# A change to a kernel

A Trainium2 kernel in raw Bass. Each change is traced through the code before it is run; then its result is given, and at the end why.

## The inputs

From the reference program:

~~~python
kernel_name = 'mk_vit_tower_d2_tok_img768_r4_dcd939'
~~~

The reference program's inputs, by name, type and shape:

~~~text
x: float32 [8, 3, 128, 128]
L0_tok_W: float32 [192, 768]
L0_tok_b: float32 [192]
L0_attn_w_inp: float32 [1, 192, 576]
L0_attn_b_inp: float32 [576]
L0_attn_w_out: float32 [1, 192, 192]
L0_attn_b_out: float32 [192]
L0_attn_omega: float32 [16, 16]
L0_ffn_Wg: float32 [192, 4]
L0_ffn_bg: float32 [4]
L0_ffn_Wge: float32 [4, 192, 8]
L0_ffn_bge: float32 [4, 8]
L0_ffn_W1: float32 [32, 192, 768]
L0_ffn_b1: float32 [32, 768]
L0_ffn_W2: float32 [32, 768, 192]
L0_ffn_b2: float32 [32, 192]
L1_attn_Wq: float32 [192, 192]
L1_attn_bq: float32 [192]
L1_attn_Wk: float32 [192, 192]
L1_attn_bk: float32 [192]
L1_attn_Wv: float32 [192, 192]
L1_attn_bv: float32 [192]
L1_attn_Wo: float32 [192, 192]
L1_attn_bo: float32 [192]
L1_ffn_gate_weight: float32 [8, 192]
L1_ffn_gate_bias: float32 [8]
L1_ffn_w1: float32 [8, 128, 192]
L1_ffn_w2: float32 [8, 192, 128]
L1_ffn_w3: float32 [8, 128, 192]
L1_ffn_sw1: float32 [128, 192]
L1_ffn_sw2: float32 [192, 128]
L1_ffn_sw3: float32 [128, 192]
~~~

## The kernel

This version passes the check below. Parts that the changes do not touch are left out, as marked.

~~~python
import math
from contextlib import ExitStack, nullcontext
import numpy as np
import concourse.bass as bass
from concourse import mybir
F32 = mybir.dt.float32
I32 = mybir.dt.int32
U32 = mybir.dt.uint32
F16 = mybir.dt.float16
ALU = mybir.AluOpType
ACT = mybir.ActivationFunctionType
X = mybir.AxisListType.X
P = 128
NIMG, NCH, IMG, PATCH = 8, 3, 128, 16
SIDE = IMG // PATCH
SEQ = SIDE * SIDE
TOK = NIMG * SEQ
NT = TOK // P
IPT = P // SEQ
D = 192
DA, DB = P, D - P
PD = NCH * PATCH * PATCH
KP = PD // P
H, HD = 12, 16
HPAD = 32
HG = P // HPAD
HB = H // HG
NPAIR = H // 2
VW = HD + 1
LN_EPS = 1e-5
RFM_EPS = 1e-6
G, EG = 4, 8
NE = G * EG
HID = 768
KH = HID // P
PICKS = 4
NOV = (TOK * PICKS) // P - 1
XW = D + DB
RING = 4
STEPS = 8
ROUNDS = NE // STEPS
OV_ROUNDS = -(-NOV // STEPS)
OVPAD = (OV_ROUNDS + 1) * STEPS
# ... lines 44 to 46 left out
N1 = E1 + 1
BIG = 1.0e30
BANK = 512
# ... lines 50 to 57 stand in the diff
def shape_constants():
    c = np.zeros((P, NCONST), np.float32)
    def put(name, a):
        c[:, CONST[name][0]:CONST[name][1]] = a
# ... lines 62 to 68 stand in the diff
    ang = pos.astype(np.float32)[:, None] * freq[None, :]
# ... lines 70 to 76 stand in the diff
    put("index", np.arange(NOV)[None, :])
    put("row", row[:, None])
    put("token", row[:, None] + P * np.arange(NT)[None, :] - TOK)
    put("y_row", row[:, None] + P * np.arange(NT)[None, :] - PICKS * TOK)
# ... lines 81 to 86 stand in the diff
    out[:, 0], out[0:DB, 1] = w[0:DA], w[DA:D]
    if twice:
        out[DB:P, 1] = w[DA:D]
    return out
def rows_of(v):
    return np.broadcast_to(v[None, :], (P, v.shape[0]))
def by_parity(v):
    return np.repeat(v.reshape(NPAIR, 2, HD).transpose(1, 0, 2).reshape(2, D // 2), SEQ, axis=0)
def packed(*parts):
    return np.ascontiguousarray(np.concatenate([np.asarray(a, np.float32).reshape(a.shape[0], -1) for a in parts], axis=1))
def laid_out(i):
    a = {}
    x = i["x"].reshape(NIMG, NCH, SIDE, PATCH, SIDE, PATCH).transpose(1, 3, 5, 0, 2, 4).reshape(KP, P, NT, P)
    a["patches"] = packed(x.transpose(1, 2, 0, 3))
    a["tok_w"] = packed(i["L0_tok_W"].T.reshape(KP, P, D).transpose(1, 0, 2))
# ... lines 102 to 110 stand in the diff
    b1T[:, :, 0:NE] = i["L0_ffn_b1"].reshape(NE, KH, P).transpose(2, 1, 0)
    wge = i["L0_ffn_Wge"].transpose(1, 0, 2).reshape(D, NE)
    a["route_in"] = packed(columns(np.concatenate([i["L0_ffn_Wg"], wge], axis=1), True), rows_of(i["L0_ffn_bg"]), rows_of(i["L0_ffn_bge"].reshape(NE)), b1T,
# ... lines 114 to 124 left out
def vit_tower(nc, dram, consts, out, dbg=None):
    es = ExitStack()
    with es:
        def sb(name, shape, dt=F32):
            return es.enter_context(nc.sbuf_tensor(name, shape, dt))
        def sem(name):
            return es.enter_context(nc.semaphore(name))
# ... lines 132 to 134 left out
        def const(name, rows=P, cols=None):
            a, b = CONST[name]
            return cst[0:rows, a:(b if cols is None else a + cols)]
# ... lines 138 to 142 left out
        def views(tile, *shapes):
            out, at = [], 0
            for shape in shapes:
                n = math.prod(shape)
                v = tile[:, at:at + n]
# ... lines 148 to 165 stand in the diff
        mv = sb("mv", [P, NT, 2])
# ... lines 167 to 176 stand in the diff
        turned = sb("turned", [P, NT, 2 * D])
        probs = sb("probs", [P, NT, H, SEQ])
        probsT = sb("probsT", [P, NT, NPAIR, P])
        patchesT = probsT[:, :, :, :].rearrange("p t j n -> p t (j n)").rearrange("p t (k n) -> p t k n", k=KP)
        rowmax = sb("rowmax", [P, NT, H])
        v_bd = sb("v_bd", [P, NIMG, NPAIR, 2 * VW])
        rden = sb("rden", [P, NT, H])
        att = sb("att", [P, NT, XW])
        attT = sb("attT", [P, NT, 2, P])
# ... lines 186 to 209 left out
        pick_g, pick_e = sb("pick_g", [P, 2, NT, G]), sb("pick_e", [P, 2, NT, NE])
        pick_gates = sb("pick_gates", [P, PICKS, NT, G])
        pick_w = sb("pick_w", [P, PICKS * NT])
# ... lines 213 to 219 stand in the diff
        hidden = turned[:, :, :].rearrange("p t n -> p (t n)").rearrange("p (b c n) -> p b c n", b=2, c=KH)
        after_probs = probs[:, :, :, :].rearrange("p t h k -> p (t h k)")
        y_back = qk_padT[:, :, :, :].rearrange("p t j n -> p t (j n)").rearrange("p t (k d) -> p t k d", k=PICKS)
# ... lines 223 to 227 left out
        silu = after_probs[:, 0:2 * TOK].rearrange("p (b n) -> p b n", b=2)
        gated = after_probs[:, 2 * TOK:4 * TOK].rearrange("p (b n) -> p b n", b=2)
        ps = es.enter_context(nc.psum_tensor("ps", [P, 8, BANK], F32))
        x_in_dma = [sem(f"x_in_dma{t}") for t in range(NT)]
        wtok_dma, const_dma, attn0_rows_dma, attn0_dma, attn1_dma = sem("wtok_dma"), sem("const_dma"), sem("attn0_rows_dma"), sem("attn0_dma"), sem("attn1_dma")
        pads_zeroed = sem("pads_zeroed")
        embed_mm = sem("embed_mm")
# ... lines 235 to 244 stand in the diff
        probsT_mm, probsT_sb = sem("probsT_mm"), sem("probsT_sb")
        att_mm, att_ready, attT_mm, attT_sb, proj_mm = sem("att_mm"), sem("att_ready"), sem("attT_mm"), sem("attT_sb"), sem("proj_mm")
        route_dma, xn_dma = sem("route_dma"), sem("xn_dma")
        logits_mm, chosen_ready, counts_mm, count_col_mm = sem("logits_mm"), sem("chosen_ready"), sem("counts_mm"), sem("count_col_mm")
        tables_ready, onehot_ready, ids_mm, ids_sb = sem("tables_ready"), sem("onehot_ready"), sem("ids_mm"), sem("ids_sb")
        pool_may = sem("pool_may")
        gates_centred, gates_exp, comb_ready = sem("gates_centred"), sem("gates_exp"), sem("comb_ready")
        extra_col_ready, extra_at_mm, ov_onehot_ready, ov_mm, tile_info_ready = (
            sem("extra_col_ready"), sem("extra_at_mm"), sem("ov_onehot_ready"), sem("ov_mm"), sem("tile_info_ready"))
        b1T_sb = sem("b1T_sb")
        combT_mm, combT_sb, b2_mm, b2_added = sem("combT_mm"), sem("combT_sb"), sem("b2_mm"), sem("b2_added")
        w_dma, x_dma, y_dma = ([sem(f"{n}{u}") for u in range(RING)] for n in ("w_dma", "x_dma", "y_dma"))
        rowsT_mm, rowsT_sb, up_mm, gelu_done, down_mm, y_ready = (
            sem("rowsT_mm"), sem("rowsT_sb"), sem("up_mm"), sem("gelu_done"), sem("down_mm"), sem("y_ready"))
        y_back_dma = [sem(f"y_back_dma{t}") for t in range(NT)]
        ffn_dma = sem("ffn_dma")
        qk_biased, rope_cos_part = sem("qk_biased"), sem("rope_cos_part")
# ... lines 262 to 265 left out
        ident = const("ident")
# ... lines 267 to 292 left out
        def _(sp):
# ... lines 294 to 314 left out
            for u in range(RING):
                sp.wait_ge(y_dma[u], 16 * ((tiles + (NE + RING - 1 - u)) // RING))
# ... lines 317 to 322 left out
        @block.gpsimd
        def _(pool):
# ... lines 325 to 334 stand in the diff
            pool.wait_ge(attn0_rows_dma, 16)
            for a in range(2):
                if a == 1:
# ... lines 338 to 340 left out
                    h_round = 0
                for t in range(NT):
# ... lines 343 to 351 stand in the diff
                        if not (first and u < RING):
                            pool.wait_ge(rowsT_mm, tile - RING + 1)
                        pool.sem_inc(pool_may, 1)
                        pool.indirect_dma_start(out=x_rows[:, x_u, :], out_offset=None, in_=xn_rows,
                                                in_offset=bass.IndirectOffsetOnAxis(ap=row_ids[:, u % STEPS, 0:1], axis=0),
                                                bounds_check=TOK - 1, oob_is_err=False).then_inc(x_dma[x_u], 16)
                    def send(i, ov_round, first, tiles):
                        for u in range(STEPS):
                            with where_tile(pool, tiles, ov_round, u):
                                with where_tile(pool, tiles, ov_round, u + IDS_AHEAD):
                                    gather(i, u + IDS_AHEAD)
                                pool.wait_ge(y_ready, i * STEPS + u + 1)
                                pool.sem_inc(pool_may, 1)
                                pool.indirect_dma_start(out=y_picks, out_offset=bass.IndirectOffsetOnAxis(ap=row_ids[:, u, 1:2], axis=0),
                                                        in_=y_rows[:, u % RING, :], in_offset=None,
                                                        bounds_check=PICKS * TOK - 1, oob_is_err=False).then_inc(y_dma[u % RING], 16)
                    pool.wait_ge(xn_dma, 16)
                    for u in range(IDS_AHEAD):
                        gather(0, u, True)
                    rounds(pool, send)
                else:
                    for t in range(NT):
                        pool.wait_ge(qk_biased, t + 1)
                        pool.tensor_tensor(fexp[:, t].rearrange("p h f -> p (h f)").rearrange("p (m n) -> p m n", m=2),
                                           turned[:, t].rearrange("p (m n) -> p m n", m=2),
                                           const("rope_cos").unsqueeze(1).to_broadcast([P, 2, D]), ALU.mult).then_inc(rope_cos_part, 1)
        @block.scalar
        def _(act):
# ... lines 380 to 382 left out
            def turned_tokens(r):
                act.wait_ge(moments, (r + 1) * NT)
# ... lines 385 to 416 stand in the diff
            act.activation(gates[:, 1, :], gates[:, 1, :], ACT.Exp).then_inc(gates_exp, 1)
            def gelus(i, ov_round, first, tiles):
                for u in range(STEPS):
                    tile = i * STEPS + u
                    if first and u == 1:
                        act.wait_ge(ov_mm, 1)
                        act.copy(b1T[:, :, NE:NE + NOV], ps[:, 7, 256:256 + KH * NOV].rearrange("p (c e) -> p c e", c=KH)).then_inc(b1T_sb, 1)
                        act.copy(tile_expert[0:1, 0:NOV], ps[0:1, 7, 384:384 + NOV]).then_inc(tile_info_ready, 1)
                    with where_tile(act, tiles, ov_round, u):
                        act.wait_ge(up_mm, tile + 1)
                        for c in range(KH):
                            last = act.activation(hidden[:, u % 2, c, :], ps[:, 2 + 2 * (u % 2) + c // 3, (c % 3) * P:(c % 3 + 1) * P], ACT.Gelu,
                                                  bias=b1T[:, c, bass.ds(tile, 1)])
# ... lines 430 to 451 left out
        def _(pe):
            pe.wait_ge(wtok_dma, 16)
            for t in range(NT):
                pe.wait_ge(x_in_dma[t], 16)
                for k in range(KP):
# ... lines 457 to 481 stand in the diff
                    if TURN_BANK[a][t] in TURN_BANK[a][:t]:
# ... lines 483 to 492 stand in the diff
                    if t == 1:
                        pe.wait_ge(qk_padT_sb, NT * a + NT)
                        pe.wait_ge(v_sb, 4 * (a + 1))
                    if t >= 2:
                        pe.wait_ge(scores_read, NT * a + t - 1)
                    for i in range(HG):
                        for j in range(HB):
                            for b in range(IPT):
                                rows, cols = slice(i * HPAD, i * HPAD + HD), slice(b * SEQ, (b + 1) * SEQ)
                                last = nc.tensor.matmul(ps[b * SEQ:(b + 1) * SEQ, 4 * (t % 2) + i, j * SEQ:(j + 1) * SEQ],
                                                        qk_padT[rows, t, j, cols], qk_padT[rows, t, HB + j, cols], start=True, stop=True)
                    last.then_inc(scores_mm, 1)
                for t in range(NT):
                    pe.wait_ge(scores_read, NT * a + (3 if t < 2 else 4))
                    if a == 1:
                        pe.wait_ge(probs_exp, t + 1)
                    for j in range(NPAIR):
                        last = nc.tensor.transpose(ps[:, 2 * t + j // 3, (j % 3) * P:(j % 3 + 1) * P],
                                                   probs[:, t, 2 * j:2 * j + 2, :].rearrange("p h k -> p (h k)"), ident)
# ... lines 512 to 550 stand in the diff
                pe.wait_ge(xnT_sb, NT + t + 1)
                nc.tensor.matmul(ps[:, t, 0:G + NE], xnT[:, 0, t * P:(t + 1) * P], wroute[:, 0, :], start=True, stop=False)
            for t in range(NT):
                rows = slice(t % 2 * DB, (t % 2 + 1) * DB)
# ... lines 555 to 558 left out
            nc.tensor.matmul(seen[:, 0:NT], const("before"), chosen[:, :, :], start=True, stop=False)
            nc.tensor.matmul(seen[:, NT], const("ones"), chosen[:, NT - 1, :], start=False, stop=False)
            for later in range(1, NT + 1):
                n = min(NT + 1 - later, NT - 1)
                last = nc.tensor.matmul(seen[:, later:later + n], const("ones"), chosen[:, 0:n, :], start=False, stop=(later == NT))
            last.then_inc(counts_mm, 1)
            for t in range(NT):
                last = nc.tensor.matmul(ps[0:NE, 6, 0:1], chosen[:, t, :], const("ones", P, 1), start=(t == 0), stop=(t == NT - 1))
# ... lines 567 to 582 left out
            def up_in(i, u):
# ... lines 584 to 590 left out
                for c in range(KH // 2):
                    for half in range(2):
                        rows = slice(half * DB, (half + 1) * DB)
# ... lines 594 to 609 left out
                            nc.tensor.matmul(ps[0:1, 7, 384:384 + NOV], const("row", NE), ov_onehot[:, :], start=True, stop=True).then_inc(ov_mm, 1)
# ... lines 611 to 628 left out
            nc.tensor.matmul(ps[0:NE, 6, 1:2], const("before", NE, NE), extra_col[:, :], start=True, stop=True).then_inc(extra_at_mm, 1)
# ... lines 630 to 658 left out
            for t in range(NT):
                rows = slice(t % 2 * DB, (t % 2 + 1) * DB)
                last = nc.tensor.matmul(gate_out(t), xnT[rows, 1, t * P:(t + 1) * P], gate_wT[rows, 1, :], start=False, stop=True, skip_group_check=True)
            last.then_inc(gate_mm, 1)
            def up1(n, u, first=False):
# ... lines 664 to 668 left out
                for m in range(2):
                    rows = slice(m * DB, (m + 1) * DB)
# ... lines 671 to 693 left out
        def _(dve):
            steps = [0]
            def step(ins):
                steps[0] += 1
                ins.then_inc(dve_step, 1)
                return steps[0]
            def after(n):
                dve.wait_ge(dve_step, n)
            def layer_norm(r):
                dve.wait_ge(deviation, r + 1)
                after(step(dve.reciprocal(rstd[:, :, 0], rstd[:, :, 0])))
                for t in range(NT):
                    dve.tensor_scalar(xn[:, t, 0:D], h[:, t], mv[:, t, 0:1], rstd[:, t], ALU.subtract, ALU.mult)
                    dve.tensor_scalar(xn[:, t, D:XW], h[:, t, DA:D], mv[:, t, 0:1], rstd[:, t], ALU.subtract, ALU.mult).then_inc(xn_ready, 1)
            def token_moments(r, t):
                dve.wait_ge(h_ready, r * NT + t + 1)
                after(step(dve.bn_stats(stats[:, t], h[:, t])))
                dve.bn_aggr(mv[:, t], stats[:, t]).then_inc(moments, 1)
            def values_out(a):
                for g in range(2):
                    dve.wait_ge(v_mm, 2 * a + g + 1)
                    for q in range(2):
# ... lines 716 to 734 stand in the diff
                    if a == 0:
                        after(step(dve.tensor_scalar(rden[:, t], o[:, :, HD], RFM_EPS * HD, None, ALU.add)))
                        after(step(dve.reciprocal(rden[:, t], rden[:, t])))
                    else:
                        after(step(dve.reciprocal(rden[:, t], o[:, :, HD])))
                    dve.tensor_tensor(att[:, t, 0:D].rearrange("p (h c) -> p h c", c=HD), o[:, :, 0:HD],
                                      rden[:, t].unsqueeze(2).to_broadcast([P, H, HD]), ALU.mult).then_inc(att_ready, 1)
                for t in range(NT):
                    dve.wait_ge(proj_mm, NT * a + t + 1)
                    dve.wait_ge(hb_ready, NT * a + t + 1)
                    dve.tensor_tensor(h[:, t], ps[:, 2 * t, 0:D], hb[:, t], ALU.add).then_inc(h_ready, 1)
# ... lines 746 to 753 stand in the diff
                token_moments(0, t)
# ... lines 755 to 771 stand in the diff
            lg = ps[:, 0:NT, 0:G + NE]
            step(dve.tensor_tensor(ggl[:, :, :], lg[:, :, 0:G], broute[:, 0:G].unsqueeze(1).to_broadcast([P, NT, G]), ALU.add))
            after(step(dve.tensor_tensor(gel[:, :, :].rearrange("p (t g) e -> p t (g e)", t=NT), lg[:, :, G:G + NE],
                                         broute[:, G:G + NE].unsqueeze(1).to_broadcast([P, NT, NE]), ALU.add)))
            def top2(jobs):
                def each(ins):
                    after([step(ins(*job)) for job in jobs][-1])
                for r in range(2):
                    src = (lambda v, rest: rest) if r else (lambda v, rest: v)
# ... lines 781 to 811 left out
            count, place = ps[:, 7, NT * NE:(NT + 1) * NE], ps[:, 7, 0:NT * NE].rearrange("p (t e) -> p t e", t=NT)
# ... lines 813 to 831 left out
                dve.tensor_tensor(row_ids[:, step_ % STEPS, :], ps[:, step_ % 2, 2 * P:2 * P + 2], const("no_row"), ALU.add).then_inc(ids_sb, 1)
# ... lines 833 to 851 left out
            after(step(dve.tensor_tensor_scan(extra_sum[:, :], const("ones", P, 1 + NE), extra[:, :], 0.0, ALU.mult, ALU.add)))
# ... lines 853 to 859 left out
            after(step(dve.tensor_scalar(ov_from[:, :], const("index", NE), extra_at[:, 0:1], None, ALU.is_ge)))
            dve.scalar_tensor_tensor(out=ov_onehot[:, :], in0=const("index", NE), scalar=extra_end[:, 0:1], in1=ov_from[:, :],
                                     op0=ALU.is_lt, op1=ALU.mult).then_inc(ov_onehot_ready, 1)
# ... lines 863 to 965 left out
            def add_expert(n, u):
                dve.wait_ge(down1_mm, n + 1)
                dve.wait_ge(summed, n)
                for t in range(NT):
                    ins = dve.scalar_tensor_tensor(out=h[:, t], in0=ps[:, 6 - 2 * u + t // 2, (t % 2) * D:(t % 2 + 1) * D],
                                                   scalar=cw[:, t, bass.ds(n - 1, 1)], in1=h[:, t], op0=ALU.mult, op1=ALU.add)
                ins.then_inc(summed, 1)
# ... lines 973 to 976 left out
            for g in range(2):
                hg = h[:, 2 * g:2 * g + 2, :]
                ins = dve.tensor_tensor(hg, ps[:, 6 + g, 0:2 * D].rearrange("p (t d) -> p t d", t=2), hg, ALU.add)
            ins.then_inc(summed, 1)
            gate_product(2, 0)
            add_expert(1, 1)
            with dve.Fori(1, N1 // 2) as i:
                gate_product(2 * i + 1, 1)
                add_expert(2 * i, 0)
                gate_product(2 * i + 2, 0)
# ... lines 987 to 993 stand in the diff
    from concourse.bass_utils import run_bass_kernel_spmd
    nc = bacc.Bacc("TRN2", target_bir_lowering=False, num_devices=1)
# ... lines 996 to 1002 left out
~~~

## The check

Each version is built for the chip and then run in the instruction-level simulator with its race detector on. The run must end, and the outputs must be finite and agree with the reference within bounds. A version can fail by a data race, a semaphore race, a deadlock, NaN or inf, wrong values, a read of memory that it has not written, or a refusal by the build. The simulator fills memory that was never written with NaN and refuses most reads of bytes that still belong to an earlier tile.

## Change 1, to the kernel above

~~~diff
--- before.py
+++ after.py
@@ -50,8 +50,8 @@
 CONST = {}
 _at = 0
 for _name, _w in (("ident", P), ("causal", SEQ), ("future", SEQ), ("rope_cos", D), ("rope_sin", D),
-                  ("before", P), ("headblock", P // HD), ("earlier", EG), ("place", P),
-                  ("ones", P), ("index", NOV), ("row", 1), ("token", NT), ("y_row", NT), ("no_row", 2), ("ov_first", OVPAD), ("ln_eps", 1)):
+                  ("before", P), ("earlier", EG), ("place", P),
+                  ("ones", P), ("index", NOV), ("row", 1), ("token", NT), ("y_row", NT), ("no_row", 2), ("ov_first", OVPAD), ("ln_eps", 1), ("rfm_eps", 1)):
     CONST[_name] = (_at, _at + _w)
     _at += _w
 NCONST = _at
@@ -62,7 +62,7 @@
     row = np.arange(P)
     pos = row % SEQ
     put("ident", np.eye(P))
-    put("causal", np.arange(SEQ)[None, :] <= pos[:, None])
+    put("causal", np.arange(SEQ)[None, :] >= pos[:, None])
     put("future", -BIG * (np.arange(SEQ)[None, :] > pos[:, None]))
     half = D // 2
     freq = (1.0 / (np.float32(10000.0) ** (np.arange(half, dtype=np.float32) * np.float32(2.0) / np.float32(D)))).astype(np.float32)
@@ -70,7 +70,6 @@
     put("rope_cos", np.repeat(np.cos(ang), 2, axis=1))
     put("rope_sin", np.stack([-np.sin(ang), np.sin(ang)], axis=2).reshape(P, D))
     put("before", row[:, None] < row[None, :])
-    put("headblock", (row[:, None] // HD == np.arange(P // HD)[None, :]) * float(HD) ** -0.25)
     put("earlier", EG - np.arange(EG)[None, :])
     put("place", 1 + np.arange(P)[None, :])
     put("ones", 1.0)
@@ -81,6 +80,7 @@
     put("no_row", np.array([TOK, PICKS * TOK])[None, :])
     put("ov_first", P * np.arange(OVPAD)[None, :])
     put("ln_eps", LN_EPS)
+    put("rfm_eps", RFM_EPS)
     return c
 def columns(w, twice=False):
     out = np.zeros((P, 2, w.shape[1]), np.float32)
@@ -102,9 +102,12 @@
     omega = np.zeros((P // HD, HD, P // HD, HD), np.float32)
     for n in range(P // HD):
         omega[n, :, n, :] = i["L0_attn_omega"].T
-    a["attn0_rows"] = packed(rows_of(i["L0_tok_b"]), i["L0_attn_b_inp"][0:2 * D].reshape(3, P).T, by_parity(i["L0_attn_b_inp"][2 * D:]),
-                             rows_of(i["L0_attn_b_out"]), omega.reshape(P, P))
-    a["attn0_w"] = packed(columns(i["L0_attn_w_inp"][0], True), columns(i["L0_attn_w_out"][0]))
+    a["attn0_rows"] = packed(rows_of(i["L0_tok_b"]), omega.reshape(P, P), rows_of(i["L0_attn_b_out"]))
+    w, b = i["L0_attn_w_inp"][0], i["L0_attn_b_inp"]
+    with_b = np.concatenate([w, b[None, :]])
+    wv = columns(w[:, 2 * D:])
+    wv[DB, 1] = b[2 * D:]
+    a["attn0_w"] = packed(with_b[:, 0:2 * D].T.reshape(3, P, D + 1).transpose(1, 0, 2), wv, columns(i["L0_attn_w_out"][0]))
     a["attn1_in"] = packed(columns(np.concatenate([i["L1_attn_Wq"], i["L1_attn_Wk"], i["L1_attn_Wv"]], axis=1), True), columns(i["L1_attn_Wo"]),
                            rows_of(i["L1_attn_bq"]), rows_of(i["L1_attn_bk"]), by_parity(i["L1_attn_bv"]), rows_of(i["L1_attn_bo"]))
     b1T = np.zeros((P, KH, NE + OVPAD), np.float32)
@@ -148,18 +151,19 @@
                 out.append(v.rearrange("p (a b) -> p a b", a=shape[0]) if len(shape) == 2 else v)
                 at += n
             return out
-        attn0_rows = sb("attn0_rows", [P, 2 * D + 3 + D // 2 + P])
-        attn0_w = sb("attn0_w", [P, 8 * D])
+        attn0_rows = sb("attn0_rows", [P, 2 * D + P])
+        attn0_w = sb("attn0_w", [P, 3 * (D + 1) + 4 * D])
         attn1_in = sb("attn1_in", [P, 8 * D + 3 * D + D // 2])
         route_in = sb("route_in", [P, 3 * (G + NE) + KH * (NE + OVPAD) + 3 * E1])
         expert_rows = sb("expert_rows", [NE, HID + D])
-        btok, bqk0, bv0, bo0, omega_raw = views(attn0_rows, (D,), (3,), (D // 2,), (D,), (P,))
-        wqkv0, wo0 = views(attn0_w, (2, 3 * D), (2, D))
+        btok, omega_raw, bo0 = views(attn0_rows, (D,), (P,), (D,))
+        wqkT0, wv0, wo0 = views(attn0_w, (3, D + 1), (2, D), (2, D))
         wqkv1, wo1, bqk1, bv1, bo1 = views(attn1_in, (2, 3 * D), (2, D), (2 * D,), (D // 2,), (D,))
         wroute, broute, b1T, gate_wT, gate_b = views(route_in, (2, G + NE), (G + NE,), (KH, NE + OVPAD), (2, E1), (E1,))
         b1_rows, b2_rows = expert_rows[:, 0:HID], expert_rows[:, HID:HID + D]
-        bv, wo, bo = [bv0, bv1], [wo0, wo1], [bo0, bo1]
-        omega_bd = sb("omega_bd", [P, P])
+        wo, bo = [wo0, wo1], [bo0, bo1]
+        omega_bd = sb("omega_bd", [P, P + P // HD])
+        w_feat = sb("w_feat", [P, 2, 2 * D + 2 * H])
         h = sb("h", [P, NT, D])
         hb = sb("hb", [P, NT, D])
         stats = sb("stats", [P, NT, 6])
@@ -167,10 +171,8 @@
         rstd = sb("rstd", [P, NT, 1])
         xn = sb("xn", [P, NT, XW])
         xnT = sb("xnT", [P, 2, TOK])
-        qkT0 = sb("qkT0", [P, 3, TOK])
         qk_pad = sb("qk_pad", [P, NT, 2 * H, HPAD])
         qk_padT = sb("qk_padT", [P, NT, 2 * HB, P])
-        fsum = sb("fsum", [P, NT, 2 * H])
         foff = sb("foff", [P, NT, 2 * H])
         fmax = sb("fmax", [P, NT, 1])
         fexp = sb("fexp", [P, NT, 2 * H, HD])
@@ -213,7 +215,7 @@
         expert_w = sb("expert_w", [P, RING, HID + HID // 2 + KH * D])
         w1, w1_tail = expert_w[:, :, 0:HID], expert_w[:, :, HID:HID + HID // 2]
         w2 = expert_w[:, :, HID + HID // 2:].rearrange("p u (c d) -> p u c d", c=KH)
-        x_rows = qkT0[:, :, :].rearrange("p c n -> p (c n)")[:, 0:RING * XW].rearrange("p (u n) -> p u n", u=RING)
+        x_rows = sb("x_rows", [P, RING, XW])
         after_exp = fexp[:, :, :, :].rearrange("p t h f -> p (t h f)")
         x_rowsT = after_exp[:, 0:4 * P].rearrange("p (b c n) -> p b c n", b=2, c=2)
         y_rows = after_exp[:, 4 * P:4 * P + RING * D].rearrange("p (u n) -> p u n", u=RING)
@@ -235,10 +237,10 @@
         h_ready, hb_ready = sem("h_ready"), sem("hb_ready")
         moments, deviation = sem("moments"), sem("deviation")
         xn_ready, xnT_mm, xnT_sb = sem("xn_ready"), sem("xnT_mm"), sem("xnT_sb")
-        omega_sb = sem("omega_sb")
-        qkT0_mm, qkT0_sb = sem("qkT0_mm"), sem("qkT0_sb")
+        omega_step, omega_sb = sem("omega_step"), sem("omega_sb")
+        w_feat_mm, w_feat_sb = sem("w_feat_mm"), sem("w_feat_sb")
         v_mm, v_sb = sem("v_mm"), sem("v_sb")
-        qk_mm, feat_centred, feat_exp, qk_pad_ready = sem("qk_mm"), sem("feat_centred"), sem("feat_exp"), sem("qk_pad_ready")
+        qk_mm, feat_centred, qk_pad_ready = sem("qk_mm"), sem("feat_centred"), sem("qk_pad_ready")
         rope_sum = sem("rope_sum")
         qk_padT_mm, qk_padT_sb = sem("qk_padT_mm"), sem("qk_padT_sb")
         scores_mm, scores_read, centred, probs_exp = sem("scores_mm"), sem("scores_read"), sem("centred"), sem("probs_exp")
@@ -325,10 +327,12 @@
             pool.memset(qk_pad[:, :, :, HD:HPAD], 0.0).then_inc(pads_zeroed, 1)
             pool.memset(v_bd[:, :, :, :], 0.0).then_inc(pads_zeroed, 1)
             pool.memset(att[:, :, D:XW], 0.0).then_inc(pads_zeroed, 1)
-            pool.wait_ge(pads_zeroed, 3)
+            pool.memset(xn[:, :, D + 1:XW], 0.0).then_inc(pads_zeroed, 1)
+            pool.memset(xn[:, :, D:D + 1], 1.0).then_inc(pads_zeroed, 1)
+            pool.wait_ge(pads_zeroed, 5)
             for par in range(2):
                 pool.memset(v_bd[par * SEQ:(par + 1) * SEQ, :, :, par * VW + HD:par * VW + HD + 1], 1.0).then_inc(pads_zeroed, 1)
-            pool.wait_ge(pads_zeroed, 5)
+            pool.wait_ge(pads_zeroed, PADS)
             pool.wait_ge(const_dma, 16)
             pool.tensor_copy(place16[:, :], const("place")).then_inc(tables_ready, 1)
             pool.tensor_copy(row_codes[:, :, :, 0], const("token").unsqueeze(2).to_broadcast([P, NT, NE])).then_inc(tables_ready, 1)
@@ -343,9 +347,6 @@
                     pool.wait_ge(h_ready, h_round * NT + t + 1)
                     pool.tensor_tensor(hb[:, t], h[:, t], bo[a][:, :], ALU.add).then_inc(hb_ready, 1)
                 if a == 0:
-                    for t in range(NT):
-                        pool.wait_ge(feat_exp, t + 1)
-                        pool.tensor_scalar(qk_pad[:, t, :, 0:HD], fexp[:, t], RFM_EPS, 1.0, ALU.add, ALU.mult).then_inc(qk_pad_ready, 1)
                     def gather(i, u, first=False):
                         tile, x_u = i * STEPS + u, u % RING
                         pool.wait_ge(ids_sb, tile + 1)
@@ -385,32 +386,56 @@
                 act.activation(rstd[:, :, 0], mv[:, :, 1], ACT.Sqrt, bias=const("ln_eps")).then_inc(deviation, 1)
                 for t in range(NT):
                     act.wait_ge(xnT_mm, r * NT + t + 1)
-                    act.copy(xnT[:, :, t * P:(t + 1) * P], ps[:, 2 * t + 1, 0:2 * P].rearrange("p (c n) -> p c n", c=2)).then_inc(xnT_sb, 1)
+                    act.copy(xnT[:, :, t * P:(t + 1) * P], ps[:, TOKENS_BANK[r > 0][t], 0:2 * P].rearrange("p (c n) -> p c n", c=2)).then_inc(xnT_sb, 1)
+            act.wait_ge(w_feat_mm, 1)
+            for c, rows in ((0, slice(0, P)), (1, slice(0, DB + 1))):
+                w = ps[rows, 4 + c, 0:3 * (P + P // HD)].rearrange("p (b n) -> p b n", b=3)
+                act.copy(w_feat[rows, c, 0:2 * D].rearrange("p (b n) -> p b n", b=3), w[:, :, 0:P]).then_inc(w_feat_sb, 1)
+                act.copy(w_feat[rows, c, 2 * D:].rearrange("p (b n) -> p b n", b=3), w[:, :, P:]).then_inc(w_feat_sb, 1)
             turned_tokens(0)
-            act.wait_ge(attn0_rows_dma, 16)
-            for c in range(3):
-                act.wait_ge(qkT0_mm, c + 1)
-                act.activation(qkT0[:, c, :], ps[:, c, :], ACT.Identity, bias=bqk0[:, c:c + 1]).then_inc(qkT0_sb, 1)
-            for t in range(NT):
+            def features(t):
                 act.wait_ge(feat_centred, t + 1)
-                act.activation(fexp[:, t].rearrange("p h f -> p (h f)"), turned[:, t], ACT.Exp).then_inc(feat_exp, 1)
+                act.activation(qk_pad[:, t, :, 0:HD], turned[:, t].rearrange("p (h f) -> p h f", f=HD), ACT.Exp).then_inc(qk_pad_ready, 1)
+            def features_turned(t):
+                act.wait_ge(qk_padT_mm, t + 1)
+                bank = TURN_BANK[0][t]
+                act.activation(qk_padT[:, t].rearrange("p (b j) n -> p b (j n)", b=2), ps[:, bank:bank + 2, 0:HB * P], ACT.Identity,
+                               bias=const("rfm_eps")).then_inc(qk_padT_sb, 1)
+            def values_out(a):
+                for g in range(2):
+                    act.wait_ge(v_mm, 2 * a + g + 1)
+                    for q in range(2):
+                        rows = slice(q * SEQ, (q + 1) * SEQ)
+                        act.copy(v_bd[rows, 4 * g:4 * g + 4, :, q * VW:q * VW + HD],
+                                 ps[rows, 6 + g, 0:2 * D].rearrange("p (b j d) -> p b j d", b=4, d=HD)).then_inc(v_sb, 1)
+            def attention_out(a):
+                for t in range(NT):
+                    act.wait_ge(attT_mm, NT * a + t + 1)
+                    act.copy(attT[:, t], ps[:, 2 * t + 1, 0:2 * P].rearrange("p (c n) -> p c n", c=2)).then_inc(attT_sb, 1)
+            act.wait_ge(pads_zeroed, PADS)
+            features(0)
+            features(1)
+            values_out(0)
+            features_turned(0)
+            features(2)
+            features_turned(1)
+            features(3)
+            features_turned(2)
+            features_turned(3)
+            attention_out(0)
             def attention(a):
                 for t in range(NT):
                     act.wait_ge(qk_padT_mm, NT * a + t + 1)
                     bank = TURN_BANK[a][t]
                     act.copy(qk_padT[:, t].rearrange("p (b j) n -> p b (j n)", b=2), ps[:, bank:bank + 2, 0:HB * P]).then_inc(qk_padT_sb, 1)
-                if a == 1:
-                    for t in range(NT):
-                        act.wait_ge(centred, t + 1)
-                        act.activation(probs[:, t].rearrange("p h k -> p (h k)"), probs[:, t].rearrange("p h k -> p (h k)"),
-                                       ACT.Exp, scale=float(HD) ** -0.5).then_inc(probs_exp, 1)
-                for t in range(NT):
-                    act.wait_ge(probsT_mm, NT * a + t + 1)
+                for t in range(NT):
+                    act.wait_ge(centred, t + 1)
+                    act.activation(probs[:, t].rearrange("p h k -> p (h k)"), probs[:, t].rearrange("p h k -> p (h k)"),
+                                   ACT.Exp, scale=float(HD) ** -0.5).then_inc(probs_exp, 1)
+                for t in range(NT):
+                    act.wait_ge(probsT_mm, t + 1)
                     act.copy(probsT[:, t].rearrange("p (b j) n -> p b (j n)", b=2), ps[:, 2 * t:2 * t + 2, 0:NPAIR // 2 * P]).then_inc(probsT_sb, 1)
-                for t in range(NT):
-                    act.wait_ge(attT_mm, NT * a + t + 1)
-                    act.copy(attT[:, t], ps[:, 2 * t + 1, 0:2 * P].rearrange("p (c n) -> p c n", c=2)).then_inc(attT_sb, 1)
-            attention(0)
+                attention_out(a)
             turned_tokens(1)
             act.wait_ge(route_dma, 32)
             act.wait_ge(gates_centred, 1)
@@ -457,25 +482,104 @@
                     last = nc.tensor.matmul(ps[:, t, 0:D], patchesT[:, t, k, :], wtokT[:, k, :],
                                             start=(k == 0), stop=(k == KP - 1))
                 last.then_inc(embed_mm, 1)
+            pe.wait_ge(attn0_dma, 16)
+            pe.wait_ge(omega_sb, 2)
+            for c, cols in ((0, slice(0, P)), (1, slice(P, D + 1))):
+                for b in range(3):
+                    last = nc.tensor.matmul(ps[0:cols.stop - cols.start, 4 + c, b * (P + P // HD):(b + 1) * (P + P // HD)],
+                                            wqkT0[:, b, cols], omega_bd[:, :], start=True, stop=True)
+            last.then_inc(w_feat_mm, 1)
             def turn_tokens(r):
                 for t in range(NT):
                     pe.wait_ge(xn_ready, r * NT + t + 1)
                     for c in range(2):
-                        last = nc.tensor.transpose(ps[:, 2 * t + 1, c * P:(c + 1) * P], xn[:, t, c * P:(c + 1) * P], ident)
+                        last = nc.tensor.transpose(ps[:, TOKENS_BANK[r > 0][t], c * P:(c + 1) * P], xn[:, t, c * P:(c + 1) * P], ident)
                     last.then_inc(xnT_mm, 1)
+            v_bank = {0: 6, 1: 7}
+            def values_dst(b, q):
+                return ps[q * SEQ:(q + 1) * SEQ, v_bank[b // 4], (b % 4) * (D // 2):(b % 4 + 1) * (D // 2)]
+            def values_main(w):
+                for b in range(NIMG):
+                    for q in range(2):
+                        nc.tensor.matmul(values_dst(b, q), xnT[:, 0, b * SEQ:(b + 1) * SEQ], w[:, 0, q], start=(b % 4 == 0), stop=False, skip_group_check=True)
+            def values_with_bias_row(wv):
+                w = wv.rearrange("p c (j q d) -> p c q j d", q=2, d=HD)
+                values_main(w)
+                rows = slice(0, DB + 1)
+                for b in range(NIMG):
+                    for q in range(2):
+                        last = nc.tensor.matmul(values_dst(b, q), xnT[rows, 1, b * SEQ:(b + 1) * SEQ], w[rows, 1, q], start=False, stop=True, skip_group_check=True)
+                last.then_inc(v_mm, 2)
             def values(wv):
                 w = wv.rearrange("p c (j q d) -> p c q j d", q=2, d=HD)
-                def dst(b, q):
-                    return ps[q * SEQ:(q + 1) * SEQ, 6 + b // 4, (b % 4) * (D // 2):(b % 4 + 1) * (D // 2)]
-                for b in range(NIMG):
-                    for q in range(2):
-                        nc.tensor.matmul(dst(b, q), xnT[:, 0, b * SEQ:(b + 1) * SEQ], w[:, 0, q], start=(b % 4 == 0), stop=False, skip_group_check=True)
+                values_main(w)
                 for k in range(NIMG // 2):
                     for b in (k, k + 4):
                         rows = slice(b // 4 * DB, (b // 4 + 1) * DB)
                         for q in range(2):
-                            last = nc.tensor.matmul(dst(b, q), xnT[rows, 1, b * SEQ:(b + 1) * SEQ], w[rows, 1, q], start=False, stop=True, skip_group_check=True)
+                            last = nc.tensor.matmul(values_dst(b, q), xnT[rows, 1, b * SEQ:(b + 1) * SEQ], w[rows, 1, q], start=False, stop=True, skip_group_check=True)
                 last.then_inc(v_mm, 2)
+            def attention_out(a):
+                for t in range(NT):
+                    pe.wait_ge(att_ready, NT * a + t + 1)
+                    for c in range(2):
+                        last = nc.tensor.transpose(ps[:, 2 * t + 1, c * P:(c + 1) * P], att[:, t, c * P:(c + 1) * P], ident)
+                    last.then_inc(attT_mm, 1)
+                for t in range(NT):
+                    pe.wait_ge(attT_sb, NT * a + t + 1)
+                    for c in range(2):
+                        last = nc.tensor.matmul(ps[:, 2 * t, 0:D], attT[:, t, c, :], wo[a][:, c, :], start=(c == 0), stop=(c == 1))
+                    last.then_inc(proj_mm, 1)
+            def turn_heads(a, t):
+                for j in range(2 * HB):
+                    last = nc.tensor.transpose(ps[:, TURN_BANK[a][t] + j // HB, (j % HB) * P:(j % HB + 1) * P],
+                                               qk_pad[:, t].rearrange("p h f -> p (h f)")[:, j * P:(j + 1) * P], ident)
+                last.then_inc(qk_padT_mm, 1)
+            def scores_by_key(t):
+                for j in range(HB):
+                    for b in range(IPT):
+                        for i in range(HG):
+                            rows, cols, half = slice(i * HPAD, i * HPAD + HD), slice(b * SEQ, (b + 1) * SEQ), slice(i % 2 * SEQ, (i % 2 + 1) * SEQ)
+                            last = nc.tensor.matmul(ps[half, 2 * t + i // 2, (j * IPT + b) * SEQ:(j * IPT + b + 1) * SEQ],
+                                                    qk_padT[rows, t, HB + j, cols], qk_padT[rows, t, j, cols], start=True, stop=True)
+                last.then_inc(scores_mm, 1)
+            def attention_0():
+                pe.wait_ge(w_feat_sb, 4)
+                rows = slice(0, DB + 1)
+                for t in range(NT):
+                    pe.wait_ge(xnT_sb, t + 1)
+                    nc.tensor.matmul(ps[:, t, 0:2 * D + 2 * H], xnT[:, 0, t * P:(t + 1) * P], w_feat[:, 0, :], start=True, stop=False)
+                    nc.tensor.matmul(ps[:, t, 0:2 * D + 2 * H], xnT[rows, 1, t * P:(t + 1) * P], w_feat[rows, 1, :], start=False, stop=True).then_inc(qk_mm, 1)
+                values_with_bias_row(wv0)
+                pe.wait_ge(pads_zeroed, PADS)
+                pe.wait_ge(qk_pad_ready, 1)
+                turn_heads(0, 0)
+                pe.wait_ge(qk_pad_ready, 2)
+                pe.wait_ge(v_sb, 4)
+                turn_heads(0, 1)
+                pe.wait_ge(qk_padT_sb, 1)
+                pe.wait_ge(feat_centred, 2)
+                scores_by_key(0)
+                pe.wait_ge(qk_pad_ready, 3)
+                turn_heads(0, 2)
+                pe.wait_ge(qk_pad_ready, 4)
+                pe.wait_ge(qk_padT_sb, 2)
+                turn_heads(0, 3)
+                scores_by_key(1)
+                pe.wait_ge(qk_padT_sb, 3)
+                scores_by_key(2)
+                pe.wait_ge(qk_padT_sb, 4)
+                scores_by_key(3)
+                for t in range(NT):
+                    pe.wait_ge(scores_read, t + 1)
+                    for b in range(IPT):
+                        for g in range(2):
+                            for j in range(HB):
+                                pair = 2 * j + g
+                                last = nc.tensor.matmul(ps[b * SEQ:(b + 1) * SEQ, 2 * t, pair * 2 * VW:(pair + 1) * 2 * VW],
+                                                        probsT[:, t, g * HB + j, b * SEQ:(b + 1) * SEQ], v_bd[:, IPT * t + b, pair, :], start=True, stop=True)
+                    last.then_inc(att_mm, 1)
+                attention_out(0)
             def attention(a):
                 for t in range(NT):
                     pe.wait_ge(qk_pad_ready, NT * a + t + 1)
@@ -483,10 +587,7 @@
                         pe.wait_ge(qk_padT_sb, NT * a + TURN_BANK[a].index(TURN_BANK[a][t]) + 1)
                     if a == 1 and t == 2:
                         pe.wait_ge(qk_biased, NT)
-                    for j in range(2 * HB):
-                        last = nc.tensor.transpose(ps[:, TURN_BANK[a][t] + j // HB, (j % HB) * P:(j % HB + 1) * P],
-                                                   qk_pad[:, t].rearrange("p h f -> p (h f)")[:, j * P:(j + 1) * P], ident)
-                    last.then_inc(qk_padT_mm, 1)
+                    turn_heads(a, t)
                 for t in range(NT):
                     if t == 0:
                         pe.wait_ge(qk_padT_sb, NT * a + (3 if a else NT))
@@ -512,39 +613,17 @@
                     last.then_inc(probsT_mm, 1)
                 pe.wait_ge(v_sb, 4 * (a + 1))
                 for t in range(NT):
-                    pe.wait_ge(probsT_sb, NT * a + t + 1)
+                    pe.wait_ge(probsT_sb, t + 1)
                     for b in range(IPT):
                         for j in range(NPAIR):
                             last = nc.tensor.matmul(ps[b * SEQ:(b + 1) * SEQ, 2 * t, j * 2 * VW:(j + 1) * 2 * VW],
                                                     probsT[:, t, j, b * SEQ:(b + 1) * SEQ], v_bd[:, IPT * t + b, j, :], start=True, stop=True)
                     last.then_inc(att_mm, 1)
-                for t in range(NT):
-                    pe.wait_ge(att_ready, NT * a + t + 1)
-                    for c in range(2):
-                        last = nc.tensor.transpose(ps[:, 2 * t + 1, c * P:(c + 1) * P], att[:, t, c * P:(c + 1) * P], ident)
-                    last.then_inc(attT_mm, 1)
-                for t in range(NT):
-                    pe.wait_ge(attT_sb, NT * a + t + 1)
-                    for c in range(2):
-                        last = nc.tensor.matmul(ps[:, 2 * t, 0:D], attT[:, t, c, :], wo[a][:, c, :], start=(c == 0), stop=(c == 1))
-                    last.then_inc(proj_mm, 1)
+                attention_out(a)
             pe.wait_ge(const_dma, 16)
+            pe.wait_ge(w_feat_sb, 4)
             turn_tokens(0)
-            pe.wait_ge(attn0_dma, 16)
-            pe.wait_ge(xnT_sb, NT)
-            for c in range(3):
-                nc.tensor.matmul(ps[:, c, :], wqkv0[:, 0, c * P:(c + 1) * P], xnT[:, 0, :], start=True, stop=False)
-            for c in range(3):
-                rows = slice(c % 2 * DB, (c % 2 + 1) * DB)
-                nc.tensor.matmul(ps[:, c, :], wqkv0[rows, 1, c * P:(c + 1) * P], xnT[rows, 1, :], start=False, stop=True).then_inc(qkT0_mm, 1)
-            pe.wait_ge(omega_sb, 1)
-            pe.wait_ge(qkT0_sb, 3)
-            for t in range(NT):
-                for c in range(3):
-                    last = nc.tensor.matmul(ps[:, t, c * P:(c + 1) * P], qkT0[:, c, t * P:(t + 1) * P], omega_bd[:, :], start=True, stop=True)
-                last.then_inc(qk_mm, 1)
-            values(wqkv0[:, :, 2 * D:3 * D])
-            attention(0)
+            attention_0()
             turn_tokens(1)
             pe.wait_ge(route_dma, 32)
             for t in range(NT):
@@ -716,19 +795,20 @@
                         rows = slice(q * SEQ, (q + 1) * SEQ)
                         dve.tensor_tensor(v_bd[rows, 4 * g:4 * g + 4, :, q * VW:q * VW + HD],
                                           ps[rows, 6 + g, 0:2 * D].rearrange("p (b j d) -> p b j d", b=4, d=HD),
-                                          bv[a][rows, :].rearrange("p (j d) -> p j d", d=HD).unsqueeze(1).to_broadcast([SEQ, 4, NPAIR, HD]),
+                                          bv1[rows, :].rearrange("p (j d) -> p j d", d=HD).unsqueeze(1).to_broadcast([SEQ, 4, NPAIR, HD]),
                                           ALU.add).then_inc(v_sb, 1)
             def attention(a):
                 for t in range(NT):
                     dve.wait_ge(scores_mm, NT * a + t + 1)
                     src = ps[:, 4 * (t % 2):4 * (t % 2) + 4, 0:HB * SEQ].rearrange("p i (j k) -> p i j k", j=HB)
                     dst = probs[:, t].rearrange("p (j i) k -> p i j k", i=HG)
-                    mask = const("future" if a else "causal").unsqueeze(1).unsqueeze(1).to_broadcast([P, HG, HB, SEQ])
-                    dve.tensor_tensor(dst, src, mask, ALU.add if a else ALU.mult).then_inc(scores_read, 1)
-                    if a == 1:
-                        dve.wait_ge(scores_read, NT * a + t + 1)
-                        after(step(dve.tensor_reduce(rowmax[:, t], probs[:, t], X, ALU.max)))
-                        dve.tensor_tensor(probs[:, t], probs[:, t], rowmax[:, t].unsqueeze(2).to_broadcast([P, H, SEQ]), ALU.subtract).then_inc(centred, 1)
+                    mask = const("future").unsqueeze(1).unsqueeze(1).to_broadcast([P, HG, HB, SEQ])
+                    dve.tensor_tensor(dst, src, mask, ALU.add).then_inc(scores_read, 1)
+                    dve.wait_ge(scores_read, NT * a + t + 1)
+                    after(step(dve.tensor_reduce(rowmax[:, t], probs[:, t], X, ALU.max)))
+                    dve.tensor_tensor(probs[:, t], probs[:, t], rowmax[:, t].unsqueeze(2).to_broadcast([P, H, SEQ]), ALU.subtract).then_inc(centred, 1)
+                attention_out(a)
+            def attention_out(a):
                 for t in range(NT):
                     dve.wait_ge(att_mm, NT * a + t + 1)
                     o = ps[:, 2 * t, 0:H * VW].rearrange("p (h c) -> p h c", c=VW)
@@ -746,8 +826,11 @@
                     token_moments(2 * a + 1, t)
             dve.wait_ge(const_dma, 16)
             dve.wait_ge(attn0_rows_dma, 16)
-            dve.tensor_tensor(omega_bd[:, :].rearrange("p (h f) -> p h f", f=HD), omega_raw.rearrange("p (h f) -> p h f", f=HD),
-                                   const("headblock").unsqueeze(2).to_broadcast([P, P // HD, HD]), ALU.mult).then_inc(omega_sb, 1)
+            dve.tensor_scalar(omega_bd[:, 0:P], omega_raw, float(HD) ** -0.25, None, ALU.mult).then_inc(omega_sb, 1)
+            dve.wait_ge(omega_sb, 1)
+            dve.tensor_reduce(omega_bd[:, P:], omega_bd[:, 0:P].rearrange("p (h f) -> p h f", f=HD), X, ALU.add).then_inc(omega_step, 1)
+            dve.wait_ge(omega_step, 1)
+            dve.tensor_scalar(omega_bd[:, P:], omega_bd[:, P:], 0.5, None, ALU.mult).then_inc(omega_sb, 1)
             for t in range(NT):
                 dve.wait_ge(embed_mm, t + 1)
                 dve.tensor_tensor(h[:, t], ps[:, t, 0:D], btok, ALU.add).then_inc(h_ready, 1)
@@ -755,17 +838,19 @@
             layer_norm(0)
             for t in range(NT):
                 dve.wait_ge(qk_mm, t + 1)
-                s = ps[:, t, 0:2 * D].rearrange("p (h f) -> p h f", f=HD)
-                step(dve.tensor_reduce(fsum[:, t], s, X, ALU.add))
+                s, half_sum = ps[:, t, 0:2 * D].rearrange("p (h f) -> p h f", f=HD), ps[:, t, 2 * D:2 * D + 2 * H]
                 step(dve.tensor_reduce(foff[:, t, 0:H], s[:, 0:H], X, ALU.max))
                 after(step(dve.tensor_reduce(fmax[:, t], ps[:, t, D:2 * D], X, ALU.max)))
-                step(dve.scalar_tensor_tensor(out=foff[:, t, 0:H], in0=fsum[:, t, 0:H], scalar=0.5, in1=foff[:, t, 0:H], op0=ALU.mult, op1=ALU.add))
-                after(step(dve.tensor_scalar(foff[:, t, H:2 * H], fsum[:, t, H:2 * H], 0.5, fmax[:, t], ALU.mult, ALU.add)))
+                step(dve.tensor_tensor(foff[:, t, 0:H], foff[:, t, 0:H], half_sum[:, 0:H], ALU.add))
+                after(step(dve.tensor_scalar(foff[:, t, H:2 * H], half_sum[:, H:2 * H], fmax[:, t], None, ALU.add)))
                 dve.tensor_tensor(turned[:, t].rearrange("p (h f) -> p h f", f=HD), s,
                                   foff[:, t].unsqueeze(2).to_broadcast([P, 2 * H, HD]), ALU.subtract).then_inc(feat_centred, 1)
-            dve.wait_ge(pads_zeroed, 5)
-            values_out(0)
-            attention(0)
+            for t in range(NT):
+                dve.wait_ge(scores_mm, t + 1)
+                dve.tensor_tensor(probsT[:, t].rearrange("p (g j) (b q) -> p g (j b) q", g=2, b=IPT),
+                                  ps[:, 2 * t:2 * t + 2, 0:HB * IPT * SEQ].rearrange("p g (m q) -> p g m q", q=SEQ),
+                                  const("causal").unsqueeze(1).unsqueeze(1).to_broadcast([P, 2, HB * IPT, SEQ]), ALU.mult).then_inc(scores_read, 1)
+            attention_out(0)
             layer_norm(1)
             dve.wait_ge(route_dma, 32)
             dve.wait_ge(logits_mm, 1)
@@ -987,7 +1072,9 @@
                 add_expert(2 * i + 1, 1)
             add_expert(N1 - 1, 0)
 TILE_INFO = 2
-TURN_BANK = ((4, 0, 4, 0), (4, 0, 2, 4))
+PADS = 7
+TURN_BANK = ((4, 6, 4, 6), (4, 0, 2, 4))
+TOKENS_BANK = ((4, 5, 6, 7), (1, 3, 5, 7))
 LAST_H = 4
 def kernel(**inputs):
     import concourse.bacc as bacc
~~~

### Trace

1. Diff inventory, in order.
 - Constants: "headblock" goes, "rfm_eps" arrives; "causal" flips to `>=`.
 - Packing: `attn0_rows` is reordered; `attn0_w` holds transposed q/k weights with a bias column, plus `wv` with its bias in row DB of chunk 1.
 - Buffers: `omega_bd` grows to P+8 columns, `w_feat` is new, `qkT0` and `fsum` go, `x_rows` becomes its own tensor.
 - Semaphores: `omega_step`, `w_feat_mm` and `w_feat_sb` are new; `qkT0_*` and `feat_exp` go.
 - Pool: two memsets on `xn[:, :, D:XW]`; waits at 5 and PADS; the eps add is removed.
 - ACT: `w_feat` copies, features into `qk_pad`, eps on the turned copy, v and attT copies.
 - PE: weight folding, TOKENS_BANK, bias-row values, `attention_0` with key-major scores.
 - DVE: omega in two parts, features from `half_sum`, mask into `probsT`; the wait on `pads_zeroed` is removed.
 - Tail: PADS=7, TURN_BANK, TOKENS_BANK.

2. PADS count. The memsets are qk_pad, v_bd, att, and two on xn, giving 5. The loop over `par` adds 2, giving 7. The pool waits 5, then 7; ACT and PE wait 7. The count closes.

3. Weight folding shapes. `wqkT0[:, b, cols]` has K=128. Output rows are 128 for c=0 and 193-128=65 for c=1. Columns are 3*136=408, below 512. ACT copies 3*128=384 and 3*8=24 columns into `w_feat`, whose width is 384+24=408. Four increments reach `w_feat_sb` 4. omega: `omega_sb` 1, wait, reduce, `omega_step` 1, wait, scale in place, `omega_sb` 2. PE waits 2. The headblock mask was 16-blocks times HD^-0.25, and the packed omega is already zero off the blocks, so dropping the mask is exact.

4. Banks in layer 0. Folding uses banks 4 and 5, and the embedding banks 0..3. `turn_tokens(0)` uses 4,5,6,7 after `pe.wait_ge(w_feat_sb, 4)`. The qk matmuls use banks 0..3: `xn_ready` comes from DVE after its embedding reads, so those reads are over. The values use 6 and 7, after `xnT_sb` 4 has been awaited at t=3. `turn_heads(0,0)` uses 4 and 5, already copied out. `turn_heads(0,1)` uses 6 and 7 after `v_sb` 4.

5. Are the scores safe? t=0 uses banks 0,1 after `feat_centred` 2. t=1 uses 2,3 after `qk_pad_ready` 4, which ACT gives only after `feat_centred` 4. t=2 uses 4,5 after `qk_padT_sb` 3, and t=3 uses 6,7 after 4. The reused turns at t=2 and t=3 wait `qk_padT_sb` 1 and 2. Within a bank, i=0 and i=1 are different row tiles but write partitions 0-63 and 64-127. The Trainium skill's PSUM page measures the collision between row tiles in one bank × quadrant, and these quadrants differ, though the vendor's sentence there speaks of the whole bank. That leaves a small residual doubt.

6. Deadlock? ACT order is features 0, 1, values, turned 0, features 2, turned 1, features 3, turned 2, 3. PE turn 1 needs `v_sb` 4, which follows `v_mm` 2 already issued. PE turn 2 needs `qk_padT_sb` 1 and feature 3; turn 3 needs feature 4 and `qk_padT_sb` 2. ACT reaches both without needing a later PE step. No cycle appears.

7. Score layout. Head 4j+i goes to half i%2 and bank i//2=g, hence pair 2j+g, which `attention_0` uses with `probsT[:, t, g * HB + j]`. Keys are now on partitions, so query >= key is the right mask. `patchesT` shares `probsT`, but the embedding matmuls were awaited through `embed_mm` before this DVE write.

8. Now the bias row. Transposing chunk 1 takes `xn[:, t, 128:256]`: features 128..191 land in rows 0..63 and column 192=D in row 64. The matmuls use `rows = slice(0, DB + 1)`, so row 64 must be 1.0 to add the bias carried by `w_feat` and `wv`. Who last writes `xn[:, t, D]`?

9. The only 1.0 comes from `pool.memset(xn[:, :, D:D + 1], 1.0)`. But `layer_norm(r)`, printed in the kernel and touched by no hunk, still contains `dve.tensor_scalar(xn[:, t, D:XW], h[:, t, DA:D], ...)`. It is called as `layer_norm(0)` and writes columns 192..255, the same bytes as both memsets. If DVE writes last, row 64 holds normalised feature 128, and q, k and v get bias times that value. If the pool writes last, the row is right.

10. Is the pair ordered? DVE before `layer_norm(0)` waits `const_dma`, `attn0_rows_dma`, `omega_sb`, `omega_step`, `embed_mm`, `dve_step` and `deviation`. `deviation` comes from ACT after `moments` and `w_feat_mm`; `w_feat_mm` comes from PE after the DMAs and `omega_sb`. In the printed lines none of these depends on `pads_zeroed`. Its waits outside the pool stand later: ACT's after `turned_tokens(0)`, PE's in `attention_0` after the values. DVE's own wait was removed, and stood after `layer_norm(0)` anyway. A few ACT and SP lines are left out and are not assumed to add one.

11. PE also reads there: `turn_tokens(0)` waits only `const_dma`, `w_feat_sb` and `xn_ready`, none of which covers the memset. So both a write against a write (pool, DVE) and a write against a read (pool, PE) on `xn[:, :, 192:256]` have no order. In the other direction, the pool waits on nothing before its memsets. Engines run independently and meet only through semaphores, as the Trainium skill's overview states.

12. Remaining places. `v_bd` and `qk_pad` writes by ACT follow its wait on PADS. DVE writes `att` in columns 0:D, disjoint from the padding; PE reads the padding after its own PADS wait. Each DVE instruction in the feature code takes one PSUM tensor. `rfm_eps` added on the padding rows is harmless, since the scores read only HD rows per group.

13. Weighing. The unordered accesses to `xn[:, :, D:XW]` hold on every schedule, and a race detector meets them at `layer_norm(0)` or the transpose, before any output is compared. Behind that stands the overwritten ones column, which would give wrong values once DVE writes last. The forecast is a data race on `xn`, with wrong values second.

Verdict before the run: it fails with a data race (chance of passing: 3 in 100).

### Result

The version failed with a data race.

~~~text
RaceCondition: Single-core race (core 0)
WRITE(xn) without proper synchronization with prior op WRITE(xn) which is Pool instruction #8, but this WRITE is only synchronized with Pool instructions through #4.
Prior Instruction I-605 :  PL Memset out=[dt.float32@xn_set+193:[[1024, 128], [256, 4], [1, 63]]] mode=Const constant=0  update:S[pads_zeroed]++1
Current Instruction I-5440 : DVE TensorScalarPtr out=[dt.float32@xn_set+192:[[1024, 128], [1, 64]]] in=[dt.float32@h_set+128:[[768, 128], [1, 64]], dt.float32@mv_set:[[8, 128], [1, 1]], dt.float32@rstd_set:[[4, 128], [1, 1]]] op0=AluOpType.subtract reverse0=False op1=AluOpType.mult reverse1=False apply_transpose=False is_tensor_scalar_addr=False is_scalar_tensor_tensor=False is_tensor_tensor_scan=False negate_second_output=False  update:S[xn_ready]++1
~~~

## Trying a fix

Steps 9 to 11 found this: the zero memset on `xn` (+193, 63 columns, Pool #8) meets I-5440, DVE's 64-column write at +192, while DVE knows the pool only through #4. Behind it, `x_rows` lost the finite bytes of `qkT0` under its skipped gather rows; it is zeroed too.

~~~diff
--- before.py
+++ after.py
@@ -330,5 +330,6 @@
             pool.memset(xn[:, :, D + 1:XW], 0.0).then_inc(pads_zeroed, 1)
             pool.memset(xn[:, :, D:D + 1], 1.0).then_inc(pads_zeroed, 1)
-            pool.wait_ge(pads_zeroed, 5)
+            pool.memset(x_rows[:, :, :], 0.0).then_inc(pads_zeroed, 1)
+            pool.wait_ge(pads_zeroed, 6)
             for par in range(2):
                 pool.memset(v_bd[par * SEQ:(par + 1) * SEQ, :, :, par * VW + HD:par * VW + HD + 1], 1.0).then_inc(pads_zeroed, 1)
@@ -623,4 +624,5 @@
             pe.wait_ge(const_dma, 16)
             pe.wait_ge(w_feat_sb, 4)
+            pe.wait_ge(pads_zeroed, PADS)
             turn_tokens(0)
             attention_0()
@@ -783,6 +785,8 @@
                 after(step(dve.reciprocal(rstd[:, :, 0], rstd[:, :, 0])))
                 for t in range(NT):
-                    dve.tensor_scalar(xn[:, t, 0:D], h[:, t], mv[:, t, 0:1], rstd[:, t], ALU.subtract, ALU.mult)
-                    dve.tensor_scalar(xn[:, t, D:XW], h[:, t, DA:D], mv[:, t, 0:1], rstd[:, t], ALU.subtract, ALU.mult).then_inc(xn_ready, 1)
+                    ins = dve.tensor_scalar(xn[:, t, 0:D], h[:, t], mv[:, t, 0:1], rstd[:, t], ALU.subtract, ALU.mult)
+                    if r > 0:
+                        ins = dve.tensor_scalar(xn[:, t, D:XW], h[:, t, DA:D], mv[:, t, 0:1], rstd[:, t], ALU.subtract, ALU.mult)
+                    ins.then_inc(xn_ready, 1)
             def token_moments(r, t):
                 dve.wait_ge(h_ready, r * NT + t + 1)
@@ -1073,5 +1077,5 @@
             add_expert(N1 - 1, 0)
 TILE_INFO = 2
-PADS = 7
+PADS = 8
 TURN_BANK = ((4, 6, 4, 6), (4, 0, 2, 4))
 TOKENS_BANK = ((4, 5, 6, 7), (1, 3, 5, 7))
~~~

`layer_norm(0)` now leaves columns 192 to 255 to the pool, and PE waits for all eight pad increments before it transposes them. `layer_norm(1)` writes there only after `scores_mm`, which PE signals past that wait. The pool reaches eight without outside help, so no cycle arises. The `x_rows` memset precedes the gathers through the same count. The remaining risk is a hidden fault in the new score layout or in a left-out line. Chance of passing: 82 in 100.

The patched version passed the check.

The run confirms that the race on `xn` is gone and no other fault shows in the simulator (the patched version was not run on a chip). The patch cures it. PE's transposes now also wait for memsets they do not read, and the later wait in `attention_0` is redundant. The `x_rows` memset was not tested alone, and whether skipped rows are read rests on left-out lines.

## Why change 1 failed

The deciding rule is that engines meet only through semaphores, as the message and the Trainium skill's overview agree. Before the change Pool did not write `xn` in the printed lines, so `layer_norm` had no second writer to be ordered against. A chip could be harmed: if DVE writes last, q, k and v biases are scaled by feature 128; if the ones memset lands between that write and the transpose, the row is right.

The trace in hindsight. The forecast of a data race was right, and steps 9 to 11 decided it. Step 10's list of DVE waits leaves out `h_ready` in `token_moments`, which DVE itself raises, so it adds no order with Pool.

Step 9's sentence that the row is right if the pool writes last is too wide: the memset must also land before PE's transpose, which step 11 finds unordered.

The message confirms the unordered writes. The memset it names covers columns 193 to 255, whose turned rows the matmuls of `attention_0` do not read. The harm comes from the ones memset at column 192, the next one in Pool's order and so also past #4. The PE read race of step 11 and the overwritten ones column of step 9 were not shown by a run; the patched version has neither. Step 10 set aside left-out ACT and SP lines, and the message settles that they do not order DVE's write after the memset. The row-tile doubt of step 5 is settled for the simulator only.

Step 12 does not ask who first writes the new separate `x_rows` where a gather skips out-of-bounds rows. The patched version zeroes it, but no run showed whether that was needed.

To carry over. When a change places constants in padding columns of an existing buffer, list every older writer of those columns, here `layer_norm`, and check that each either leaves them alone or is ordered before the constants are written or after their last read. Check also that each reader waits for the constants before its first read.
